# A change to a kernel

A Trainium2 kernel in raw Bass. Each change is traced through the code before it is run; then its result is given, and at the end why.

## The inputs

The reference program's inputs, by name, type and shape:

~~~text
x: float32 [6250, 64]
src: int32 [200000]
dst: int32 [200000]
edge_attr_64: float32 [200000, 64]
L0_gnn_Wl: float32 [64, 64]
L0_gnn_Wr: float32 [64, 64]
L0_gnn_att: float32 [1, 4, 16]
L0_gnn_W1: float32 [64, 128]
L0_gnn_b1: float32 [64]
L0_gnn_W2: float32 [64, 64]
L0_gnn_b2: float32 [64]
L1_gnn_W1: float32 [64, 128]
L1_gnn_b1: float32 [128]
L1_gnn_W2: float32 [128, 64]
L1_gnn_b2: float32 [64]
L1_gnn_bn_gamma: float32 [64]
L1_gnn_bn_beta: float32 [64]
~~~

## The kernel

This version passes the check below. Parts that the changes do not touch are left out, as marked.

~~~python
from contextlib import ExitStack
import numpy as np
import concourse.bass as bass
from concourse import mybir
F32 = mybir.dt.float32
BF16 = mybir.dt.bfloat16
I32 = mybir.dt.int32
ALU = mybir.AluOpType
ACT = mybir.ActivationFunctionType
AX = mybir.AxisListType
P = 128
N, E, D = 6250, 200000, 64
HEADS = 4
DH = D // HEADS
# ... lines 15 to 17 left out
BLOCKS = -(-N // P)
LAST = N - (BLOCKS - 1) * P
# ... lines 20 to 26 left out
GROUP_TILES = 4
GROUP = GROUP_TILES * P
LOG_P, LOG_ROW = 7, 12
ROW = 1 << LOG_ROW
SORT_LOG = LOG_P + LOG_ROW
NODE_BITS = 13
NODE_MASK = (1 << NODE_BITS) - 1
KEY_BIT = 1 << (2 * NODE_BITS + 1)
NO_KEY = float(np.array([KEY_BIT | ((1 << 2 * NODE_BITS) - 1)], np.int32).view(np.float32)[0])
CHUNKS = 13
CHUNK_ROWS = 32
GROUPS = 832
assert GROUPS * GROUP >= 2 * E + BLOCKS * (GROUP - 1) and GROUPS * GROUP <= 1 << SORT_LOG
TILES = GROUPS * GROUP_TILES
CHUNK_GROUPS = GROUPS // CHUNKS
CHUNK_TILES = TILES // CHUNKS
ROW_TILES = CHUNK_TILES // CHUNK_ROWS
SCAN = ROW_TILES * P
STEP_GROUPS = 2
STEP_TILES = STEP_GROUPS * GROUP_TILES
STEP = STEP_TILES * P
STEPS = GROUPS // STEP_GROUPS
CHUNK_STEPS = STEPS // CHUNKS
GATHER_SLOTS = 8
LAG = 4
PAD = GATHER_SLOTS * STEP_TILES
SORTED_STEPS = (1 << SORT_LOG) // STEP
FAR = 8192.0
BIG = 1e30
ACCW = DH + 1
SHIFT = 16384
# ... lines 58 to 61 left out
def load_blocks(eng, tile, dram, sem):
    full = (BLOCKS - 1) * P
    eng.dma_start(tile[:, 0:BLOCKS - 1, :], dram[0:full, :].rearrange("(b p) f -> p b f", p=P)).then_inc(sem, 16)
    eng.dma_start(tile[0:LAST, BLOCKS - 1, :], dram[full:N, :]).then_inc(sem, 16)
def store_blocks(eng, dram, tile, sem):
    full = (BLOCKS - 1) * P
    eng.dma_start(dram[0:full, :].rearrange("(b p) f -> p b f", p=P), tile[:, 0:BLOCKS - 1, :]).then_inc(sem, 16)
    eng.dma_start(dram[full:N, :], tile[0:LAST, BLOCKS - 1, :]).then_inc(sem, 16)
class Chain:
    def __init__(self, eng, sem):
        self.eng, self.sem, self.n = eng, sem, 0
    def link(self, ins):
        self.n += 1
        ins.then_inc(self.sem, 1)
        self.eng.wait_ge(self.sem, self.n)
class Memory:
    pass
def layernorm_steps(m, chain, dve, x, h, square, s_var, s_std, turn):
    chain.link(nc_reduce(dve, m.mean[:, :], x[:, :, :]))
    chain.link(dve.tensor_scalar(m.mean[:, :], m.mean[:, :], 1.0 / D, None, ALU.mult))
    spread = m.mean[:, :].unsqueeze(2).to_broadcast([P, BLOCKS, D])
# ... lines 83 to 92 left out
    spread = m.rstd[:, :].unsqueeze(2).to_broadcast([P, BLOCKS, D])
# ... lines 94 to 96 left out
def build(nc, t, out, stop=None):
    with ExitStack() as whole:
        m = Memory()
        m.nc, m.t, m.out = nc, t, out
        def sb(name, shape, dt, ctx=whole):
            return ctx.enter_context(nc.sbuf_tensor(name, shape, dt))
        def sem(name):
# ... lines 104 to 110 stand in the diff
        m.gr_rows = nc.dram_tensor("gr_rows", (STEPS, P, STEP_TILES * D), F32).ap()
        m.place_rows = nc.dram_tensor("place_rows", (SORTED_STEPS, STEP), BF16).ap()
        m.pen_rows = nc.dram_tensor("pen_rows", (SORTED_STEPS, SCAN), BF16).ap()
        m.h = sb("h_sb", [P, BLOCKS, D], F32)
        m.src = sb("src_sb", [P, EDGE_COLS], I32)
        m.dst = sb("dst_sb", [P, EDGE_COLS], I32)
        m.ident = sb("ident", [P, P], F32)
        m.ident_bf = sb("ident_bf", [P, P], BF16)
        m.ones = sb("ones", [P, P], F32)
        m.iota_row = sb("iota_row", [P, P], F32)
        m.iota_node = sb("iota_node", [P, BLOCKS], F32)
        m.att = sb("att_sb", [P, D], F32)
# ... lines 123 to 134 left out
        m.blk_i = sb("blk_i", [1, GROUPS + (LAG + 2) * STEP_GROUPS], I32)
        m.blk_f = sb("blk_f", [1, GROUPS], F32)
# ... lines 137 to 140 left out
        m.acc = sb("acc", [P, BLOCKS, 3, HEADS * ACCW], F32)
        layer0, keys_ctx = (whole.enter_context(ExitStack()) for _ in range(2))
        m.place = sb("place", [P, TILES + PAD], F32, layer0)
        m.row_of = sb("row_of", [P, TILES + PAD], I32, layer0)
# ... lines 145 to 176 left out
def prepare(m, ctx):
    nc, t, sb, sem, bank = m.nc, m.t, m.sb, m.sem, m.bank
# ... lines 179 to 200 left out
    iota_group = sb("iota_group", [BLOCKS, GROUPS], F32, ctx)
    past = sb("past", [BLOCKS, GROUPS], F32, ctx)
# ... lines 203 to 227 left out
    with nc.Block() as block:
        @block.sync
        def _(sp):
            sp.wait_ge(s_init, 1)
            load_blocks(sp, m.x, t["x"], s_x)
            sp.wait_ge(s_init, 2)
            for dram, tile in ((t["src"], m.src), (t["dst"], m.dst)):
                sp.dma_start(tile[:, 0:FULL_COLS].rearrange("p (g t) -> p g t", t=EDGE_TILES),
                             dram[0:FULL_EDGES].rearrange("(g p t) -> p g t", p=P, t=EDGE_TILES)).then_inc(s_edges, 16)
                sp.dma_start(tile[0:TAIL_PARTS, FULL_COLS:EDGE_COLS],
                             dram[FULL_EDGES:E].rearrange("(p t) -> p t", t=EDGE_TILES)).then_inc(s_edges, 16)
            sp.wait_ge(s_lr, len(rounds))
            store_blocks(sp, m.gr_table, gr, s_grt)
            sp.dma_start(m.gl_table[:, :, :].rearrange("b p f -> p b f"), gl[:, :, :]).then_inc(s_grt, 16)
            sp.wait_ge(s_grt, 48)
        @block.scalar
        def _(act):
            for dram, tile in (
                (t["L0_gnn_Wl"], w_l0[:, 0, :]), (t["L0_gnn_Wr"], w_l0[:, 1, :]),
                (t["L0_gnn_W1"], w1_l0[:, :]), (t["L0_gnn_W2"], w2_l0[:, :]),
                (t["L0_gnn_att"].rearrange("a h d -> a (h d)").to_broadcast([P, D]), m.att[:, :]),
                (t["L0_gnn_b1"].unsqueeze(1), m.b1_l0[:, :]),
                (t["L0_gnn_b2"].unsqueeze(0).to_broadcast([P, D]), m.b2_l0[:, :]),
                (t["L1_gnn_W1"], m.w1_l1[:, :]), (t["L1_gnn_b1"].unsqueeze(1), m.b1_l1[:, :]),
                (t["L1_gnn_W2"], m.w2_l1[:, :]),
                (t["L1_gnn_b2"].unsqueeze(1), m.cols_l1[:, 0:1]),
                (t["L1_gnn_bn_gamma"].unsqueeze(1), m.cols_l1[:, 1:2]),
                (t["L1_gnn_bn_beta"].unsqueeze(1), m.cols_l1[:, 2:3]),
# ... lines 256 to 273 left out
        @block.gpsimd
        def _(pool):
            pool.memset(m.ident[:, :], 0.0).then_inc(s_ident, 1)
            pool.iota(m.iota_row[:, :], [[1, P]], base=0, channel_multiplier=0,
                      allow_small_or_imprecise_dtypes=True).then_inc(s_const, 1)
            pool.iota(m.iota_node[:, :], [[P, BLOCKS]], base=0, channel_multiplier=1,
                      allow_small_or_imprecise_dtypes=True).then_inc(s_const, 1)
            pool.iota(iota_group[:, :], [[1, GROUPS]], base=0, channel_multiplier=0,
                      allow_small_or_imprecise_dtypes=True).then_inc(s_const, 1)
            pool.iota(ordinal[:, :], [[P, GROUP_TILES]], base=0, channel_multiplier=1,
                      allow_small_or_imprecise_dtypes=True).then_inc(s_const, 1)
            pool.iota(pad_key[:, :], [[1, BLOCKS]], base=0, channel_multiplier=0).then_inc(s_const, 1)
            pool.wait_ge(s_ident, 1)
            pool.affine_select(out=m.ident[:, :], in_=m.ident[:, :], compare_op=ALU.not_equal, fill=1.0, base=0,
                               pattern=[[-1, P]], channel_multiplier=1).then_inc(s_ident, 1)
            pool.wait_ge(s_ident, 2)
            pool.tensor_copy(m.ident_bf[:, :], m.ident[:, :]).then_inc(s_const, 1)
            pool.wait_ge(s_span, 1)
            pool.partition_all_reduce(spans[:, :, :].rearrange("p a g -> p (a g)"),
                                      span[:, :, :].rearrange("p a g -> p (a g)"), P,
                                      bass.bass_isa.ReduceOp.max).then_inc(s_spans, 1)
        @block.tensor
        def _(pe):
# ... lines 297 to 322 left out
            half = GROUPS // 2
# ... lines 324 to 327 left out
        @block.vector
        def _(dve):
# ... lines 330 to 333 left out
            dve.memset(src_f[:, :], FAR)
# ... lines 335 to 355 left out
            c.link(dve.tensor_scalar(bias[:, :], m.iota_node[:, :], m.iota_node[:, 0:1], -1.0, ALU.subtract, ALU.mult))
# ... lines 357 to 361 left out
            for b in range(VECTOR_COUNTS):
                c.link(dve.tensor_scalar(junk, src_f[:, :], float(P * (b + 1)), None, ALU.is_lt, ALU.add,
                                         accum_out=below[:, b:b + 1]))
            dve.wait_ge(s_cnt_act, BLOCKS - VECTOR_COUNTS)
            c.link(dve.tensor_scalar(below[:, VECTOR_COUNTS:], below[:, VECTOR_COUNTS:], -0.5, float(EDGE_COLS), ALU.mult,
# ... lines 367 to 383 left out
            c.link(dve.scalar_tensor_tensor(m.shift[:, :], blocks_f[:, 1, :], float(SHIFT + 1), step_f[:, 0:EDGE_GROUPS],
# ... lines 385 to 389 left out
            c.link(dve.tensor_scalar(room[:, :], counts[:, :], -1.0, float(1 << SORT_LOG), ALU.mult, ALU.add))
# ... lines 391 to 399 left out
            c.link(dve.tensor_tensor(unused[:, :, :], ordinal[:, :].unsqueeze(1).to_broadcast([P, BLOCKS, GROUP_TILES]),
                                     room_f[:, :].unsqueeze(2).to_broadcast([P, BLOCKS, GROUP_TILES]), ALU.is_ge))
# ... lines 402 to 405 left out
            c.link(dve.tensor_tensor(pads.rearrange("p (b i) -> p b i", i=GROUP_TILES), unused[:, :, :],
                                     pad_key[:, :].unsqueeze(2).to_broadcast([P, BLOCKS, GROUP_TILES]), ALU.bitwise_or))
# ... lines 408 to 411 left out
            half = GROUPS // 2
            for i in range(2):
                c.link(dve.tensor_scalar(m.blk_f[:, i * half:(i + 1) * half], bank[6 + i][0:1, 0:half],
                                         float(BLOCKS - 1), None, ALU.min))
            dve.memset(m.blk_i[:, GROUPS:], 0)
            c.link(dve.tensor_copy(m.blk_i[:, 0:GROUPS], m.blk_f[:, :]))
def sort(m, ctx):
    nc, sb, sem, bank = m.nc, m.sb, m.sem, m.bank
# ... lines 420 to 423 left out
    s_chain = sem("s_sort_dve")
    s_ready = sem("s_sort_ready")
    s_tr = sem("s_sort_tr")
    s_moved = sem("s_sort_moved")
    turns = 2 * LOG_P
    HALF = ROW // 2
    banks = HALF // 512
    split = 3
    held = []
    with nc.Block() as block:
        @block.gpsimd
        def _(pool):
            pool.iota(bits[:, :], [[0, LOG_P]], base=0, channel_multiplier=1).then_inc(s_num, 1)
        @block.vector
        def _(dve):
            c = Chain(dve, s_chain)
            at = 0
            def one_pass(distance, at, lo=0, n=ROW):
                va, vb = (m.keys[i][:, lo:lo + n].rearrange("p (a two c) -> p two a c", two=2, c=distance)
                          for i in (at, 1 - at))
                dve.tensor_tensor(vb[:, 0], va[:, 0], va[:, 1], ALU.min)
                c.link(dve.tensor_tensor(vb[:, 1], va[:, 0], va[:, 1], ALU.max))
            def one_pass_by_runs(distance, at, run):
                form = "p (a way b two c) -> p way two a b c"
                sizes = dict(way=2, two=2, b=run // (2 * distance), c=distance)
                va, vb = (m.keys[i][:, :].rearrange(form, **sizes) for i in (at, 1 - at))
# ... lines 450 to 453 left out
            def passes(distances, at, lo, n):
                for i, distance in enumerate(distances):
                    one_pass(distance, (at + i) % 2, lo, n)
# ... lines 457 to 464 left out
            for stage in range(1, LOG_ROW):
                for i in reversed(range(stage)):
                    one_pass_by_runs(1 << i, at, 1 << stage)
                    at = 1 - at
            c.link(dve.tensor_scalar(m.keys[at][:, :], m.keys[at][:, :], turn[:, 0:1], None, ALU.mult))
            within = [1 << i for i in reversed(range(LOG_ROW))]
            for stage in range(LOG_ROW, SORT_LOG + 1):
                which = stage - LOG_ROW
                if stage > LOG_ROW:
                    across = [1 << i for i in reversed(range(which))]
                    for half in range(2):
                        dve.wait_ge(s_moved, ((len(held) - 1) * 2 + half + 1) * banks)
                        passes(across, at, half * HALF, HALF)
                        dve.engine_nop().then_inc(s_ready, 1)
                    at = (at + which) % 2
                    held.append(at)
                    at = 1 - at
                    for k in range(banks):
                        dve.wait_ge(s_moved, (len(held) * 2 - 1) * banks + k + 1)
                        va, vb = (m.keys[i][:, :].rearrange("p (two c) -> p two c", two=2)[:, :, 512 * k:512 * (k + 1)]
                                  for i in (at, 1 - at))
# ... lines 486 to 488 left out
                else:
                    one_pass(within[0], at)
                at = 1 - at
                if stage == SORT_LOG:
                    passes(within[1:], at, 0, ROW)
                    at = (at + LOG_ROW - 1) % 2
                else:
                    passes(within[1:-split], at, 0, ROW)
                    at = (at + LOG_ROW - 1 - split) % 2
                    for half in range(2):
                        passes(within[-split:], at, half * HALF, HALF)
                        done = m.keys[(at + split) % 2][:, half * HALF:(half + 1) * HALF]
                        c.link(dve.tensor_scalar(done, done, turn[:, which + 1:which + 2], None, ALU.mult))
                        dve.engine_nop().then_inc(s_ready, 1)
                    at = (at + split) % 2
                    held.append(at)
                    at = 1 - at
            m.sorted_in = at
        @block.tensor
        def _(pe):
            for n in range(turns):
                for half in range(2):
                    pe.wait_ge(s_ready, 2 * n + half + 1)
                    for k in range(half * banks, (half + 1) * banks):
                        for i in range(4):
                            j = 4 * k + i
                            last = pe.transpose(bank[k][:, i * P:(i + 1) * P], m.keys[held[n]][:, j * P:(j + 1) * P],
                                                m.ident[:, :])
                        last.then_inc(s_tr, 1)
        @block.scalar
        def _(act):
            for n in range(turns):
                for k in range(2 * banks):
                    act.wait_ge(s_tr, n * 2 * banks + k + 1)
                    nc.scalar.copy(m.keys[1 - held[n]][:, 512 * k:512 * (k + 1)], bank[k][:, :]).then_inc(s_moved, 1)
    return m.sorted_in
def decode(m, ctx, final):
    nc, sb, sem, bank = m.nc, m.sb, m.sem, m.bank
    keys, spare = m.keys[final], m.keys[1 - final]
    seg = sb("seg", [P, ROW], F32, ctx)
    seg_i = sb("seg_i", [P, ROW], I32, ctx)
    place_r = sb("place_r", [P, ROW], BF16, ctx)
    pen_r = sb("pen_r", [P, ROW], BF16, ctx)
# ... lines 532 to 537 stand in the diff
    s_place_r, s_pen_r = sem("s_place_r"), sem("s_pen_r")
    s_rows = sem("s_dec_rows")
    s_tr = sem("s_dec_tr")
    s_moved = sem("s_dec_moved")
    squares = ROW // P
    rows = TILES // squares
    def tile_view(tile, k):
        return tile[:, 0:TILES].rearrange("p (r j) -> p j r", j=squares)[:, 4 * k:4 * k + 4, :]
    with nc.Block() as block:
        @block.sync
        def _(sp):
            sp.wait_ge(s_seg, 1)
            sp.dma_start(before[1:P, :], seg[0:P - 1, ROW - 1:ROW]).then_inc(s_before, 16)
            sp.wait_ge(s_place_r, 1)
            sp.dma_start(m.place_rows[:, :].rearrange("(p s) c -> p (s c)", p=P), place_r[:, :]).then_inc(s_rows, 16)
            sp.wait_ge(s_pen_r, 1)
            sp.dma_start(m.pen_rows[:, :].rearrange("(p s) c -> p (s c)", p=P), pen_r[:, :]).then_inc(s_rows, 16)
            sp.wait_ge(s_rows, 32)
        @block.tensor
        def _(pe):
            for k in range(8):
                for i in range(4):
                    j = 4 * k + i
                    last = pe.transpose(bank[k][:, i * P:(i + 1) * P], keys[:, j * P:(j + 1) * P], m.ident[:, :])
                last.then_inc(s_tr, 1)
        @block.scalar
        def _(act):
            for k in range(8):
                act.wait_ge(s_tr, k + 1)
                squares4 = bank[k][:, :].rearrange("p (j r) -> p j r", j=4)[:, :, 0:rows]
                nc.scalar.copy(tile_view(key_t, k), squares4).then_inc(s_moved, 1)
        @block.vector
        def _(dve):
# ... lines 571 to 573 left out
            c.link(dve.tensor_single_scalar(seg_i[:, :], key, NODE_MASK, ALU.bitwise_and))
            c.link(dve.tensor_scalar(pad_f[:, :], seg_i[:, :], float(NODE_MASK), None, ALU.is_equal))
            c.link(dve.tensor_scalar(seg_i[:, :], key, NODE_BITS, NODE_MASK, ALU.logical_shift_right, ALU.bitwise_and))
            dve.scalar_tensor_tensor(seg[:, :], seg_i[:, :], 2.0, pad_f[:, :], ALU.mult, ALU.add).then_inc(s_seg, 1)
            c.link(dve.tensor_single_scalar(seg_i[:, :], seg_i[:, :], P - 1, ALU.bitwise_and))
            dve.scalar_tensor_tensor(place_r[:, :], pad_f[:, :], FAR, seg_i[:, :], ALU.mult, ALU.add).then_inc(s_place_r, 1)
            dve.wait_ge(s_seg, 1)
            dve.wait_ge(s_place_r, 1)
            c.link(dve.tensor_tensor(pad_f[:, 1:ROW], seg[:, 1:ROW], seg[:, 0:ROW - 1], ALU.not_equal))
            dve.wait_ge(s_before, 16)
            c.link(dve.tensor_tensor(pad_f[:, 0:1], seg[:, 0:1], before[:, :], ALU.not_equal))
            dve.tensor_scalar(pen_r[:, :], pad_f[:, :], -BIG, None, ALU.mult).then_inc(s_pen_r, 1)
            dve.wait_ge(s_moved, 8)
            dve.wait_ge(s_pen_r, 1)
# ... lines 588 to 595 stand in the diff
            c.link(dve.memset(m.row_of[:, TILES:TILES + PAD], 0))
def attention(m, ctx):
    nc, sb, sem, bank = m.nc, m.sb, m.sem, m.bank
    U = GATHER_SLOTS
    V = 4
    outer = CHUNK_STEPS // U
    SW = STEP_TILES * D
    PAIRS = STEP_TILES * HEADS
    rows = [sb(f"rows{k}", [P, STEP_TILES, D], F32, ctx) for k in range(U)]
    rows2 = [sb(f"rows_again{k}", [P, STEP_TILES, D], F32, ctx) for k in range(V)]
    place_b = [sb(f"place_b{k}", [P, STEP], BF16, ctx) for k in range(V)]
    hot_t = [sb(f"hot_t{k}", [P, STEP], F32, ctx) for k in range(LAG)]
    gl_s = [sb(f"gl_step{k}", [P, STEP_GROUPS, D], F32, ctx) for k in range(U)]
    hot2 = [sb(f"hot_sum{k}", [P, STEP_TILES, P], BF16, ctx) for k in range(LAG)]
    fore = sb("fore", [P, SCAN], F32, ctx)
    z, leaky = (fore[:, i * SW:(i + 1) * SW].rearrange("p (g f) -> p g f", f=D) for i in range(2))
    wide = sb("wide", [P, SW + STEP_TILES * HEADS * ACCW], F32, ctx)
    top = wide[:, 0:SCAN]
    weighed = wide[:, 0:SW].rearrange("p (g f) -> p g f", f=D)
    rest = wide[:, SW:].rearrange("p (g w) -> p g w", g=STEP_TILES)
    terms = sb("terms", [P, PAIRS, ACCW], F32, ctx)
    parts = [sb(f"parts{k}", [P, STEP_TILES, 3, HEADS * ACCW], BF16, ctx) for k in range(LAG)]
# ... lines 618 to 626 left out
    link = sb("link", [1, HEADS, CHUNK_ROWS], F32, ctx)
# ... lines 628 to 637 left out
    s_gath = [sem(f"s_gath{k}") for k in range(U)]
    s_store = [sem(f"s_store{k}") for k in range(U)]
    s_load = [sem(f"s_load{k}") for k in range(V)]
    s_place = [sem(f"s_place{k}") for k in range(V)]
    s_gl = [sem(f"s_gl{k}") for k in range(U)]
    s_hot = sem("s_hot")
    s_hi, s_rest, s_mid, s_parts = sem("s_hi"), sem("s_rest"), sem("s_mid"), sem("s_parts")
    s_step = sem("s_step")
    s_z, s_leaky, s_weighed = sem("s_z"), sem("s_leaky"), sem("s_weighed")
# ... lines 647 to 666 left out
            self.sum = c >= 1
    def loop(part, body):
        for i in range(outer):
            body(part, part.c * outer + i, i == 0)
    def walk(turn):
        for c in range(CHUNKS + 1):
# ... lines 673 to 678 stand in the diff
    with nc.Block() as block:
        @block.gpsimd
        def _(pool):
            def body(j):
                for k in range(U):
                    q = U * j + k
                    at_least(pool, s_store[k], j * 16)
                    at_least(pool, s_z, q - U + 1)
                    pool.sem_inc(s_pool, 1)
                    for g in range(STEP_TILES):
                        tile = q * STEP_TILES + g
                        pool.indirect_dma_start(rows[k][:, g, :], None, m.gr_table[:, :],
                                                bass.IndirectOffsetOnAxis(m.row_of[:, tile:tile + 1], 0)
                                                ).then_inc(s_gath[k], 16)
            for j in range(CHUNKS * outer):
                body(j)
        @block.tensor
        def _(pe):
            def left(slot, loads):
                pe.wait_ge(s_gl[slot], loads * 16 * STEP_GROUPS)
                for g in range(STEP_TILES):
                    last = pe.matmul(bank[slot % LAG][:, g * D:(g + 1) * D], hot_t[slot % LAG][:, g * P:(g + 1) * P],
                                     gl_s[slot][:, g // GROUP_TILES, :], start=True, stop=True)
                return last
            def scatter(slot):
                for g in range(STEP_TILES):
                    last = pe.matmul(sums_of(slot, g // GROUP_TILES), hot2[slot][:, g, :],
                                     parts[slot][:, g, :, :].rearrange("p w f -> p (w f)"),
                                     start=g % GROUP_TILES == 0, stop=g % GROUP_TILES == GROUP_TILES - 1)
                return last
            def body(part, j, first):
                for k in range(U):
                    q = U * j + k
                    if part.sum:
                        pe.wait_ge(s_parts, q - CHUNK_STEPS + 1)
                    else:
                        pe.wait_ge(s_hot, q + LAG + 1)
                    if part.score:
                        last = left((k + LAG) % U, j + (k + LAG) // U + 1)
                    if part.sum:
                        last = scatter(k % LAG)
# ... lines 720 to 748 left out
            for q in range(LAG):
# ... lines 750 to 759 left out
        @block.scalar
        def _(act):
            def load_pens(c):
                for h in range(HEADS):
                    act.dma_start(pen_s[h * CHUNK_ROWS:(h + 1) * CHUNK_ROWS, 0:SCAN],
                                  m.pen_rows[bass.ds(c * CHUNK_ROWS, CHUNK_ROWS), :]).then_inc(s_pens, 16)
            load_pens(0)
            def load_place(q, slot):
                at_least(act, s_hot, q - V + 1)
                act.dma_start(place_b[slot][:, :], m.place_rows[bass.ds(q, 1), :].to_broadcast([P, STEP])
                              ).then_inc(s_place[slot], 16)
            def load_left(q, slot):
                for i in range(STEP_GROUPS):
                    blk = act.value_load(m.blk_i[0:1, bass.ds(q * STEP_GROUPS + i, 1)], min_val=0, max_val=BLOCKS - 1)
                    act.dma_start(gl_s[slot][:, i, :], m.gl_table[bass.ds(blk, 1), :, :].rearrange("b p f -> p (b f)")
                                  ).then_inc(s_gl[slot], 16)
            def load_again(r):
                at_least(act, s_terms, r - V + 1)
                act.dma_start(rows2[r % V][:, :, :].rearrange("p g f -> p (g f)"),
                              m.gr_rows[bass.ds(r, 1), :, :].rearrange("q p f -> p (q f)")).then_inc(s_load[r % V], 16)
            def keep(q, loads):
                act.wait_ge(s_gath[q % U], loads)
                act.dma_start(m.gr_rows[bass.ds(q, 1), :, :].rearrange("q p f -> p (q f)"),
                              rows[q % U][:, :, :].rearrange("p g f -> p (g f)")).then_inc(s_store[q % U], 16)
            for q in range(LAG + 2):
                load_place(q, q % V)
                load_left(q, q)
            def body(part, j, first):
                for k in range(U):
                    q, r = U * j + k, U * j + k - CHUNK_STEPS
                    if part.score:
                        load_place(q + LAG + 2, (k + LAG + 2) % V)
                        load_left(q + LAG + 2, (k + LAG + 2) % U)
                        keep(q, (j + 1) * 16 * STEP_TILES)
# ... lines 794 to 796 left out
                    nc.scalar.copy(parts[k % LAG][:, :, 0, :], terms_by_tile).then_inc(s_hi, 1)
                    act.wait_ge(s_rest, r + 1)
                    nc.scalar.copy(parts[k % LAG][:, :, 1, :], rest[:, :, :]).then_inc(s_mid, 1)
                    if (r + V) // CHUNK_STEPS == r // CHUNK_STEPS:
                        load_again(r + V)
            def turn(part):
# ... lines 803 to 806 left out
                for k in range(U):
# ... lines 808 to 822 left out
                if c + 1 < CHUNKS:
                    load_pens(c + 1)
                act.wait_ge(s_back_ps, c + 1)
                out, in_ = half_of_weights(0)
                nc.scalar.copy(out, in_).then_inc(s_weights_act, 1)
            walk(turn)
            act.wait_ge(s_pens, CHUNKS * 16 * HEADS)
            for q in range(STEPS + LAG + 2 - V, STEPS + LAG + 2):
                act.wait_ge(s_place[q % V], (q // V + 1) * 16)
                act.wait_ge(s_gl[q % U], (q // U + 1) * 16 * STEP_GROUPS)
# ... lines 833 to 840 stand in the diff
                                  ).then_inc(s_hot, 1)
            def accumulate(r, slot, i):
                blk = dve.value_load(m.blk_i[0:1, bass.ds(r * STEP_GROUPS + i, 1)], min_val=0, max_val=BLOCKS - 1)
                sums = m.acc[:, bass.ds(blk, 1), :, :].rearrange("p b w f -> p (b w f)")
                at_least(dve, s_acc, STEP_GROUPS * r + i)
                dve.tensor_tensor(sums, sums, sums_of(slot, i), ALU.add).then_inc(s_acc, 1)
            def body(part, j, first):
                for k in range(U):
                    q, r = U * j + k, U * j + k - CHUNK_STEPS
                    add = part.sum and not (first and k < LAG)
                    tile = q * STEP_TILES - part.c * CHUNK_TILES
                    dve.wait_ge(s_step, q + 1)
                    if part.score:
                        dve.wait_ge(s_gath[k], (j + 1) * 16 * STEP_TILES)
                        dve.tensor_tensor(z[:, :, :], bank[k % LAG][:, 0:SW].rearrange("p (g f) -> p g f", f=D),
                                          rows[k][:, :, :], ALU.add).then_inc(s_z, 1)
                    if part.sum:
                        weight = weights[:, bass.ds(tile, STEP_TILES), :].rearrange("p g h -> p (g h)")
                        dve.wait_ge(s_load[k % V], place_loads(j - outer, k))
                        dve.tensor_tensor(terms[:, :, 0:DH],
                                          rows2[k % V][:, :, :].rearrange("p g (h f) -> p (g h) f", f=DH),
                                          weight.unsqueeze(2).to_broadcast([P, PAIRS, DH]), ALU.mult)
                        dve.tensor_copy(terms[:, :, DH:ACCW], weight.unsqueeze(2)).then_inc(s_terms, 1)
                    if add:
                        accumulate(r - LAG, k % LAG, 0)
                    if part.score:
                        hot_of(q + LAG, k % LAG, (k + LAG) % V, place_loads(j, k + LAG))
                        dve.wait_ge(s_z, q + 1)
                        dve.scalar_tensor_tensor(leaky[:, :, :], z[:, :, :], SLOPE, z[:, :, :], ALU.mult,
                                                 ALU.max).then_inc(s_leaky, 1)
                    if add:
                        accumulate(r - LAG, k % LAG, 1)
                    if part.sum:
# ... lines 874 to 884 stand in the diff
                                          ).then_inc(s_parts, 1)
                    if part.score:
                        dve.wait_ge(s_weighed, q + 1)
                        dve.sem_inc(s_dve_wait, 1)
                        nc_reduce(dve, scores[:, bass.ds(tile, STEP_TILES), :].rearrange("p g h -> p (g h)"),
                                  weighed[:, :, :].rearrange("p g (h f) -> p (g h) f", f=DH)).then_inc(s_score, 1)
            def scan(part):
# ... lines 892 to 914 left out
                chain.link(dve.tensor_scalar(same[:, :], ahead[:, :, 1], 0.0, None, ALU.is_equal))
# ... lines 916 to 921 left out
                if part.sum:
                    chain.link(dve.tensor_tensor(newer[:, :], latest[:, :, 0], back[:, :, 0], ALU.max))
                    chain.link(dve.tensor_tensor(newer[:, :], latest[:, :, 0], newer[:, :], ALU.subtract))
                    chain.link(dve.tensor_copy(again[:, HEADS:HEADS + 1], m.place[0:1, bass.ds(c * CHUNK_TILES, 1)]))
# ... lines 926 to 939 left out
                if part.sum:
                    blk = dve.value_load(m.blk_i[0:1, bass.ds(c * CHUNK_GROUPS, 1)], min_val=0, max_val=BLOCKS - 1)
                    chain.link(dve.tensor_scalar(is_node[:, :], m.iota_node[:, 0:1], again_all[:, HEADS:HEADS + 1], None,
                                                 ALU.is_equal))
# ... lines 944 to 946 left out
                    sums = m.acc[:, bass.ds(blk, 1), :, :].rearrange("p b w (h f) -> p (b w) h f", f=ACCW)
                    chain.link(dve.tensor_tensor(sums, sums, factor[:, :].unsqueeze(1).unsqueeze(3).to_broadcast(
                        [P, 3, HEADS, ACCW]), ALU.mult))
                dve.wait_ge(s_back_ps, c + 1)
                out, in_ = half_of_weights(1)
                dve.tensor_copy(out, in_).then_inc(s_weights_dve, 1)
# ... lines 953 to 958 stand in the diff
            dve.memset(link[:, :, :], -BIG)
            chain.link(dve.memset(inits[:, :, :], -BIG))
            for q in range(LAG):
                hot_of(q, q, q % V, (q // V + 1) * 16)
            def turn(part):
                c = part.c
                loop(part, body)
                if part.sum:
                    for i in range(LAG):
                        dve.wait_ge(s_step, c * CHUNK_STEPS + CHUNK_STEPS + i + 1)
                        for g in range(STEP_GROUPS):
                            accumulate((c - 1) * CHUNK_STEPS + CHUNK_STEPS - LAG + i, i, g)
# ... lines 971 to 974 left out
def attention_nodes(m, ctx):
    nc, sb, sem, bank = m.nc, m.sb, m.sem, m.bank
# ... lines 977 to 992 left out
    with nc.Block() as block:
        @block.gpsimd
        def _(pool):
            pool.iota(m.nodes[:, :], [[1, BLOCKS * P]], base=0, channel_multiplier=0,
                      allow_small_or_imprecise_dtypes=True).then_inc(s_layer1, 1)
            pool.memset(m.agg[:, :, :, :], 0.0).then_inc(s_layer1, 1)
            pool.tensor_copy(m.dst_f[:, :], m.dst[:, :]).then_inc(s_layer1, 1)
            pool.wait_ge(s_layer1, 3)
        @block.sync
        def _(sp):
            sp.wait_ge(s_preset, 1)
            load_blocks(sp, m.x, m.t["x"], s_x)
            sp.wait_ge(s_h2, 1)
            store_blocks(sp, m.h2_table, m.h, s_stored)
            sp.wait_ge(s_stored, 32)
        @block.tensor
        def _(pe):
# ... lines 1010 to 1042 left out
        @block.scalar
        def _(act):
            def move(r):
                n = rounds[r][1]
                if r >= 2:
                    act.wait_ge(s_hid_ps, r - 1)
                act.wait_ge(s_in_ps, r + 1)
                nc.scalar.copy(mixed_t[r % 2][:, 0:n * P], bank[r % 2][0:D, 0:n * P]).then_inc(s_in, 1)
                nc.scalar.copy(normed_t[r % 2][:, 0:n * P], bank[6 + r % 2][0:D, 0:n * P]).then_inc(s_in, 1)
            def gelu(r):
                n = rounds[r][1]
                act.wait_ge(s_hid_ps, r + 1)
                if r >= 2:
                    act.wait_ge(s_out_ps, r - 1)
                nc.scalar.activation(hidden_t[r % 2][:, 0:n * P], bank[2 + r % 2][0:D, 0:n * P], ACT.Gelu,
                                     bias=m.b1_l0[:, :]).then_inc(s_hid, 1)
            for r in range(len(rounds) + 1):
                if r < len(rounds):
                    move(r)
                if r >= 1:
                    gelu(r - 1)
            act.wait_ge(s_var, 1)
            nc.scalar.activation(m.rstd[:, :], m.var[:, :], ACT.Sqrt).then_inc(s_std, 1)
        @block.vector
        def _(dve):
            chain = Chain(dve, s_chain)
            by_head = m.acc[:, :, 0, :].rearrange("p b (h w) -> p b h w", w=ACCW)
            dve.memset(m.x[:, BLOCKS - 1, :], 0.0).then_inc(s_preset, 1)
            for w in (2, 1):
                chain.link(dve.tensor_tensor(m.acc[:, :, w - 1, :], m.acc[:, :, w - 1, :], m.acc[:, :, w, :], ALU.add))
            chain.link(dve.tensor_scalar(share[:, :].rearrange("p (b h) -> p b h", h=HEADS), by_head[:, :, :, DH], 1e-16, None,
                                         ALU.add))
            chain.link(dve.reciprocal(share[:, :], share[:, :]))
            dve.tensor_tensor(mixed[:, :, :].rearrange("p b (h f) -> p b h f", f=DH), by_head[:, :, :, 0:DH],
                              share[:, :].rearrange("p (b h) -> p b h", h=HEADS).unsqueeze(3).to_broadcast(
                                  [P, BLOCKS, HEADS, DH]), ALU.mult).then_inc(s_mixed, 1)
            dve.wait_ge(s_x, 32)
            chain.link(dve.tensor_tensor(m.x[:, :, :], m.x[:, :, :],
                                         m.b2_l0[:, :].unsqueeze(1).to_broadcast([P, BLOCKS, D]), ALU.add))
            for r, (b, n) in enumerate(rounds):
                dve.wait_ge(s_out_ps, r + 1)
                dve.tensor_tensor(m.x[:, b:b + n, :], m.x[:, b:b + n, :],
                                  bank[4 + r % 2][:, 0:n * D].rearrange("p (b f) -> p b f", f=D), ALU.add
                                  ).then_inc(s_add, 1)
            dve.wait_ge(s_add, len(rounds))
            layernorm_steps(m, chain, dve, m.x, m.h, mixed, s_var, s_std, 1).then_inc(s_h2, 1)
def messages(m, ctx):
    nc, sb, sem, bank = m.nc, m.sb, m.sem, m.bank
    attrs = m.t["edge_attr_64"]
    U, V = 6, 3
    HALF = EDGE_TILES // 2
    HALVES = 2 * EDGE_GROUPS
    SW = HALF * D
    rows = [sb(f"message{k}", [P, HALF, D], F32, ctx) for k in range(U)]
# ... lines 1097 to 1101 left out
    s_gath = [sem(f"s_edge_gath{k}") for k in range(U)]
# ... lines 1103 to 1110 left out
    def steps_before(eng, g):
        return eng.value_load(m.step_of[0:1, g:g + 1], min_val=0, max_val=BLOCKS * EDGE_GROUPS)
    def message_of(h):
        return bank[4 + h % 2][:, 0:SW].rearrange("p (t f) -> p t f", f=D)
    with nc.Block() as block:
        @block.gpsimd
        def _(pool):
            for h in range(HALVES):
                k = h % U
                at_least(pool, s_message, h - U + 1)
                pool.sem_inc(s_pool, 1)
                for e in range(HALF):
                    tile = h * HALF + e
                    pool.indirect_dma_start(rows[k][:, e, :], None, m.h2_table[:, :],
                                            bass.IndirectOffsetOnAxis(m.src[:, tile:tile + 1], 0)).then_inc(s_gath[k], 16)
        @block.sync
        def _(sp):
            full = attrs[0:FULL_EDGES, :].rearrange("(g p t) f -> g p (t f)", p=P, t=EDGE_TILES)
            tail = attrs[FULL_EDGES:E, :].rearrange("(p t) f -> p (t f)", t=EDGE_TILES)
            for g in range(EDGE_GROUPS):
                k = g % V
                at_least(sp, s_message, 2 * (g - V + 1))
                if g == EDGE_GROUPS - 1:
                    sp.dma_start(edge[k][0:TAIL_PARTS, :, :, :].rearrange("p a t f -> p (a t f)"), tail).then_inc(s_edge[k], 16)
                else:
                    sp.dma_start(edge[k][:, :, :, :].rearrange("p a t f -> p (a t f)"),
                                 full[g:g + 1, :, :].rearrange("g p f -> p (g f)")).then_inc(s_edge[k], 16)
        @block.tensor
        def _(pe):
            def scatter(out, one_hot, h, first, last):
                for e in range(HALF):
                    done = pe.matmul(out[:, 0:3 * D], one_hot[:, e, :], parts[h % 4][:, e, :, :].rearrange("p w f -> p (w f)"),
                                     start=first and e == 0, stop=last and e == HALF - 1)
                return done
            before = steps_before(pe, 0)
            for g in range(EDGE_GROUPS):
                end = steps_before(pe, g + 1)
                pe.wait_ge(s_parts, 2 * g + 1)
                scatter(bank[g % 2], hot[2 * g % 4], 2 * g, True, False)
                pe.wait_ge(s_parts, 2 * g + 2)
                scatter(bank[g % 2], hot[(2 * g + 1) % 4], 2 * g + 1, False, True).then_inc(s_first_ps, 1)
                with pe.If_lt(pe.to_reg(before), pe.to_reg(end)), pe.Fori(before, end) as r:
                    pe.wait_ge(s_hot, r + 1)
                    scatter(bank[2], hot_more[:, 0, :, :], 2 * g, True, False)
                    scatter(bank[2], hot_more[:, 1, :, :], 2 * g + 1, False, True).then_inc(s_sum_ps, 1)
                before = end
        @block.scalar
        def _(act):
            for h in range(HALVES):
                act.wait_ge(s_message, h + 1)
                nc.scalar.copy(parts[h % 4][:, :, 0, :], message_of(h)).then_inc(s_hi, 1)
                act.wait_ge(s_rest, h + 1)
                nc.scalar.copy(parts[h % 4][:, :, 1, :], message_of(h)).then_inc(s_mid, 1)
        @block.vector
        def _(dve):
            def hot_of(out, numbers, to, n):
                return dve.tensor_tensor(out, numbers.unsqueeze(1).to_broadcast([P, n, P]),
                                         to.unsqueeze(2).to_broadcast([P, n, P]), ALU.is_equal)
            def add_first(g, steps):
                blk = dve.value_load(m.first_of[0:1, g:g + 1], min_val=0, max_val=BLOCKS - 1)
                sums = m.agg[:, bass.ds(blk, 1), :, :].rearrange("p b w f -> p (b w f)")
# ... lines 1172 to 1174 left out
            dve.tensor_copy(bank[3][:, 0:P], m.iota_row[:, :]).then_inc(s_rel, 1)
            to_first = m.dst_f[:, :].rearrange("p (g t) -> p g t", t=EDGE_TILES)
            dve.tensor_tensor(to_first, to_first,
                              m.first_all[:, :].unsqueeze(2).to_broadcast([P, EDGE_GROUPS, EDGE_TILES]),
# ... lines 1179 to 1182 left out
            for g in range(EDGE_GROUPS):
                for way in range(2):
# ... lines 1185 to 1188 left out
                    dve.wait_ge(s_gath[k], (h // U + 1) * 16 * HALF)
# ... lines 1190 to 1198 left out
                with dve.If_lt(dve.to_reg(before), dve.to_reg(end)):
                    moved = dve.value_load(m.shift[0:1, g:g + 1], min_val=SHIFT - BLOCKS * EDGE_GROUPS,
                                           max_val=SHIFT + BLOCKS)
                    with dve.Fori(before, end) as r:
                        blk = nc.s_assert_within(r + moved - SHIFT, 0, BLOCKS - 1, skip_runtime_bounds_check_because=
# ... lines 1204 to 1214 left out
def message_nodes(m, ctx):
    nc, sb, sem, bank = m.nc, m.sb, m.sem, m.bank
# ... lines 1217 to 1234 left out
    with nc.Block() as block:
        @block.tensor
        def _(pe):
# ... lines 1238 to 1275 left out
        def _(act):
            def move(r):
                n = rounds[r][1]
                if r >= 2:
                    act.wait_ge(s_hid_ps, r - 1)
                act.wait_ge(s_in_ps, r + 1)
                nc.scalar.copy(agg_t[r % 2][:, 0:n * P], bank[r % 2][0:D, 0:n * P]).then_inc(s_in, 1)
            def result(r):
                b, n = rounds[r]
                act.wait_ge(s_y_ps, r + 1)
                cols = slice(b * P, min((b + n) * P, N))
                nc.scalar.activation(y[:, cols], bank[4 + r % 2][0:D, 0:cols.stop - cols.start], ACT.Identity,
                                     bias=m.cols_l1[:, 0:1], accum_out=part[:, r:r + 1]).then_inc(s_y, 1)
            for r in range(len(rounds) + 2):
                if r < len(rounds):
                    move(r)
                if r >= 2:
                    result(r - 2)
            act.wait_ge(s_mean, 1)
            nc.scalar.activation(square, y[:, 0:N], ACT.Square, bias=stats[:, 0:1], accum_out=stats[:, 1:2]
                                 ).then_inc(s_square, 1)
            act.wait_ge(s_var, 1)
            nc.scalar.activation(stats[:, 2:3], stats[:, 1:2], ACT.Sqrt).then_inc(s_std, 1)
        @block.vector
        def _(dve):
# ... lines 1301 to 1315 left out
            dve.tensor_scalar(stats[:, 1:2], stats[:, 1:2], 1.0 / N, BN_EPS, ALU.mult, ALU.add).then_inc(s_var, 1)
# ... lines 1317 to 1332 left out
        def _(sp):
            sp.wait_ge(s_add, len(turns))
            store_blocks(sp, m.out, m.x, s_out)
            sp.wait_ge(s_out, 32)
# ... lines 1337 to 1352 left out
~~~

## The check

Each version is built for the chip and then run in the instruction-level simulator with its race detector on. The run must end, and the outputs must be finite and agree with the reference within bounds. A version can fail by a data race, a semaphore race, a deadlock, NaN or inf, wrong values, a read of memory that it has not written, or a refusal by the build. The simulator fills memory that was never written with NaN and refuses most reads of bytes that still belong to an earlier tile.

## Change 1, to the kernel above

~~~diff
--- before.py
+++ after.py
@@ -104,7 +104,10 @@
             return whole.enter_context(nc.semaphore(name))
         m.sb, m.sem = sb, sem
         m.s_pool = sem("s_pool")
-        m.bank = [whole.enter_context(nc.psum_tensor(f"bank{i}", [P, 512], F32)) for i in range(8)]
+        m.bank = [whole.enter_context(nc.psum_tensor(f"bank{i}", [P, 512], F32)) for i in range(4)]
+        m.pair = whole.enter_context(nc.psum_tensor("pair", [P, 2, 512], F32))
+        m.bank += [m.pair[:, i, :] for i in range(2)]
+        m.bank += [whole.enter_context(nc.psum_tensor(f"bank{i}", [P, 512], F32)) for i in range(6, 8)]
         m.gr_table = nc.dram_tensor("gr_table", (N, D), F32).ap()
         m.h2_table = nc.dram_tensor("h2_table", (N, D), F32).ap()
         m.gl_table = nc.dram_tensor("gl_table", (BLOCKS, P, D), F32).ap()
@@ -532,6 +535,7 @@
     pad_f = spare
     before = sb("before", [P, 1], F32, ctx)
     key_t = sb("key_t", [P, TILES], F32, ctx)
+    pad_row = sb("pad_row", [P, 1], F32, ctx)
     s_chain = sem("s_dec_dve")
     s_seg = sem("s_seg")
     s_before = sem("s_before")
@@ -588,8 +592,11 @@
             key = key_t[:, :].bitcast(I32)
             pad_t, place = seg_i[:, 0:TILES], spare[:, 0:TILES].bitcast(I32)
             c.link(dve.tensor_single_scalar(pad_t, key, NODE_MASK, ALU.bitwise_and))
-            c.link(dve.tensor_scalar(m.row_of[:, 0:TILES], pad_t, float(N - 1), None, ALU.min))
             c.link(dve.tensor_scalar(m.place[:, 0:TILES], pad_t, float(NODE_MASK), FAR, ALU.is_equal, ALU.mult))
+            c.link(dve.tensor_scalar(pad_row[:, :], m.iota_node[:, 0:1], float(N // P) / FAR, -float(NODE_MASK) / FAR, ALU.mult,
+                                     ALU.add))
+            c.link(dve.scalar_tensor_tensor(m.row_of[:, 0:TILES], m.place[:, 0:TILES], pad_row[:, 0:1], pad_t, ALU.mult,
+                                            ALU.add))
             c.link(dve.tensor_scalar(place, key, NODE_BITS, P - 1, ALU.logical_shift_right, ALU.bitwise_and))
             c.link(dve.tensor_tensor(m.place[:, 0:TILES], m.place[:, 0:TILES], place, ALU.add))
             dve.memset(m.place[:, TILES:TILES + PAD], 0.0)
@@ -673,6 +680,9 @@
             turn(Part(c))
     def sums_of(slot, i):
         return bank[4 + slot][:, i * 3 * HEADS * ACCW:(i + 1) * 3 * HEADS * ACCW]
+    spare = STEP_GROUPS * 3 * HEADS * ACCW
+    iota_ps = m.pair[:, :, spare:spare + P // 2]
+    att_ps = m.pair[:, :, spare + P // 2:spare + (P + D) // 2]
     terms_by_tile = terms[:, :, :].rearrange("p (g h) w -> p g (h w)", h=HEADS)
     def place_loads(j, k):
         return (j * (U // V) + k // V + 1) * 16
@@ -833,8 +843,8 @@
         @block.vector
         def _(dve):
             chain = Chain(dve, s_chain)
-            att = m.att[:, :].unsqueeze(1).to_broadcast([P, STEP_TILES, D])
-            places = m.iota_row[:, :].unsqueeze(1).to_broadcast([P, STEP_TILES, P])
+            att = att_ps.unsqueeze(1).to_broadcast([P, STEP_TILES, 2, D // 2])
+            places = iota_ps.unsqueeze(1).to_broadcast([P, STEP_TILES, 2, P // 2])
             def hot_of(q, slot, place_slot, loads):
                 dve.wait_ge(s_place[place_slot], loads)
                 dve.tensor_scalar(hot_t[slot][:, :], place_b[place_slot][:, :], m.iota_node[:, 0:1], None, ALU.is_equal
@@ -874,11 +884,14 @@
                         dve.wait_ge(s_hi, r + 1)
                         dve.tensor_tensor(rest[:, :, :], terms_by_tile, parts[k % LAG][:, :, 0, :], ALU.subtract
                                           ).then_inc(s_rest, 1)
-                        at = m.place[:, bass.ds(r * STEP_TILES, STEP_TILES)].unsqueeze(2).to_broadcast([P, STEP_TILES, P])
-                        dve.tensor_tensor(hot2[k % LAG][:, :, :], places, at, ALU.is_equal)
+                        at = m.place[:, bass.ds(r * STEP_TILES, STEP_TILES)].unsqueeze(2).unsqueeze(3).to_broadcast(
+                            [P, STEP_TILES, 2, P // 2])
+                        dve.tensor_tensor(hot2[k % LAG][:, :, :].rearrange("p g (b n) -> p g b n", b=2), places, at, ALU.is_equal)
                     if part.score:
                         dve.wait_ge(s_leaky, q + 1)
-                        dve.tensor_tensor(weighed[:, :, :], leaky[:, :, :], att, ALU.mult).then_inc(s_weighed, 1)
+                        dve.tensor_tensor(weighed[:, :, :].rearrange("p g (b f) -> p g b f", b=2),
+                                          leaky[:, :, :].rearrange("p g (b f) -> p g b f", b=2), att, ALU.mult
+                                          ).then_inc(s_weighed, 1)
                     if part.sum:
                         dve.wait_ge(s_mid, r + 1)
                         dve.tensor_tensor(parts[k % LAG][:, :, 2, :], rest[:, :, :], parts[k % LAG][:, :, 1, :], ALU.subtract
@@ -953,6 +966,8 @@
                 dve.wait_ge(s_weights_dve, c + 1)
                 dve.wait_ge(s_weights_act, c + 1)
             chain.link(dve.memset(m.acc[:, :, :, :], 0.0))
+            chain.link(dve.tensor_copy(iota_ps, m.iota_row[:, :].rearrange("p (b n) -> p b n", b=2)))
+            chain.link(dve.tensor_copy(att_ps, m.att[:, :].rearrange("p (b f) -> p b f", b=2)))
             dve.memset(pen_s[:, SCAN:SCAN + 1], 0.0)
             dve.memset(least[:, :, :], -BIG)
             dve.memset(latest[:, :, :], -BIG)
~~~

### Trace

1. The hunks in order.
 - `build`: banks 4 and 5 become views `m.pair[:, i, :]` of one [P, 2, 512] F32 PSUM tensor; banks 0-3, 6 and 7 stay separate.
 - `decode`: a new `pad_row` [P, 1] F32. `m.row_of` is now `place * pad_row + pad_t` instead of a `min`, and is computed after the first write of `m.place`.
 - `attention` names: `spare` = 2·3·4·17 = 408, `iota_ps` = columns 408:472 of both halves of the pair, `att_ps` = columns 472:504 of both.
 - `att` and `places` now broadcast from PSUM in a (2, half) form.
 - The `hot2` and `weighed` instructions are reshaped to match. No semaphore is added.
 - Two linked `tensor_copy` fill `iota_ps` and `att_ps` before the walk.

2. PSUM space: four banks, then 2·512·4 = 4096 bytes, then two banks, is eight banks of 2 KiB. `bank[4][:, a:b]` and `bank[4 + r % 2][0:D, 0:n * P]` slice a [P, 512] view just as they sliced the tensor. The largest printed use is 512 columns, so no view is overrun.

3. Is `pad_row` right? With N // P = 48 and p = `m.iota_node[:, 0:1]`, it is (48p − 8191)/8192, exact because 8192 is a power of two. For a pad, `m.place` holds 8192, so the product is 48p − 8191, and adding `pad_t` = 8191 gives 48p. Row p = 0 gives 0, p = 64 gives 3072, p = 127 gives 6096, all below 6250. For a real edge `m.place` is 0 and the row is `pad_t`, the node in the low bits of the key. Every intermediate is an integer below 2^24 and `c.link` waits after each instruction, so the rows are legal.

4. Do the changed pad rows alter a result? A pad's segment is `seg_i * 2 + pad_f`, which keeps it apart from real edges, and its place is at least 8192, so its one-hot row in `hot2` is zero. The gathered row is finite `gr` data. Nothing printed lets it reach a sum.

5. Columns of the spare space: `sums_of(slot, 1)` ends at 2·204 = 408 and `att_ps` ends at 504, under 512. `iota_ps` has 64 columns per half and two halves, so 128; `att_ps` has 2·32 = 64 = D. Bytes are disjoint from the sums.

6. Operand rules. `places` is [P, 8, 2, 64], three free dimensions; the passing `sums` by `factor` multiply of shape [P, 3, HEADS, ACCW] already has that rank. `hot2` takes `places` from PSUM and `at` from SBUF; `weighed` takes `leaky` from SBUF and `att` from PSUM. Each has one tensor input from PSUM, the limit that the Trainium skill (PSUM page) sets for VectorE. The copies write F32, a 4-byte dtype. The split of `n` into (b n) matches the layout of `m.iota_row` and of `att`, so values are right when first written.

7. First write before first read: both copies are `chain.link`ed ahead of `walk`, and the priming `left` matmuls write banks `slot % LAG`, which are 0-3. The fill of banks 4 and 5 does not meet them.

8. Does the matmul's `start=True` in bank 4 destroy the constants? It clears written bits across the bank, not data, and `scatter` addresses columns below 408 only. Data of 408:504 survive those matmuls.

9. Can TensorE write bank 4 or 5 while VectorE reads them? Take c = 1, whose first q is 32 and r = 0. VectorE at r = 0 reads `iota_ps` for `hot2[0]`, later reads `att_ps` for `weighed`, then increments `s_parts` to 1. TensorE at q = 32 has `pe.wait_ge(s_parts, q - CHUNK_STEPS + 1)`, that is 1; it passes, and `scatter(0)` issues eight matmuls into `bank[4]`. Meanwhile VectorE does the reduce and goes to q = 33.

10. What must VectorE wait for at q = 33 before it reads the pair? The lines are `dve.wait_ge(s_step, 34)`, `s_gath`, `s_load`, then `s_place`, `s_z`, `s_hi`, and `s_leaky` ahead of `weighed`. Of these only `s_step` can carry TensorE's progress. Its increments stand in lines left out, but the consumer shows the lag: at r VectorE accumulates `sums_of` of r − LAG under `s_step >= q + 1`, and the tail accumulates step CHUNK_STEPS − LAG + i under `c * CHUNK_STEPS + CHUNK_STEPS + i + 1`. So a value q + 1 stands for the scatter of r − 4, and TensorE's body q takes it to q + 5. The scatter of r = 0 would bring it to 37, while VectorE at q = 33 needs 34.

11. Does another chain close it? `s_hi` and `s_mid` come from ScalarE, which follows `s_rest` and the terms. `s_gath` and `s_load` follow DMAs. `s_acc` and `s_z` come from VectorE itself. None names the scatter of r = 0. So `hot2[1]` (read of columns 408:472 in both halves) and `scatter(0)` (write of bank 4) have no order. At q = 34, `scatter(1)` in bank 5 meets the reads of r = 2 the same way. A middle trip, r = 16 with slot 0, repeats it, and every fourth pair of steps does so until the end of the last sum chunk, where `hot2` still reads.

12. Do disjoint columns excuse it? The Trainium skill (PSUM page) states that TensorE write against VectorE read in one bank and the same 32-partition quadrant collides even at disjoint columns, raising an error and returning wrong data. Both accesses cover all 128 partitions, so all four quadrants are shared. In the old code `places` and `att` lay in SBUF, and VectorE's only read of banks 4-7 in the loop was `accumulate`, a slot whose next scatter waits for a later `s_parts`. The new reads lack that separation.

13. The remaining place: the scan's transposes and `half_of_weights` write some PSUM banks in lines left out. Whether they reach columns 408:504 of banks 4 and 5, where the constants have no second fill, cannot be settled. If they did, values would be wrong from chunk 1 on.

14. Weighing: shapes, addresses, rows and build rules hold. The unordered read of banks 4 and 5 against `scatter` recurs from the first sum steps and no printed wait closes it. Overwriting by the scan is possible but unseen. The forecast is a PSUM bank conflict reported as a data race in chunk 1.

Verdict before the run: it fails with a data race (chance of passing: 14 in 100).

### Result

The version failed with a data race.

~~~text
PsumBankConflict: PSUM bank conflict (core 0): DVE READ(pair) and the earlier PE WRITE(pair) both use PSUM bank 4, partitions 0-31, and nothing orders them: the earlier instruction is PE instruction #913 and engine DVE is only synchronized with PE instructions through #897.
Prior Instruction I-14066 :  PE Matmult out=[dt.float32@pair_set+204:[[1024, 128], [1, 204]]] in=[dt.bfloat16@parts0_set+1428:[[1632, 128], [1, 204]], dt.bfloat16@hot_sum0_set+896:[[1024, 128], [1, 128]]] start_tensor_calc=False stop_tensor_calc=True tile_size=(128, 128) tile_position=(0, 0)  update:S[s_step]++1
Current Instruction I-38383 : DVE TensorTensor out=[dt.bfloat16@hot_sum1_set:[[1024, 128], [1, 1024]]] in=[dt.float32@pair_set+408:[[1024, 128], [0, 8], [512, 2], [1, 64]], dt.float32@place_set+8:[[3392, 128], [1, 8], [0, 2], [0, 64]]] op=AluOpType.is_equal 
~~~

## Trying a fix

Steps 9 to 11 found it: PE #913, scatter(0), ends s_step at 37; DVE's hot_sum1 read at q = 33 waits only for 34. Wait for q + LAG there. Step 13's overwrite is likely, as left fills banks 0-3: refill each turn.

~~~diff
--- before.py
+++ after.py
@@ -885,4 +885,5 @@
                         dve.tensor_tensor(rest[:, :, :], terms_by_tile, parts[k % LAG][:, :, 0, :], ALU.subtract
                                           ).then_inc(s_rest, 1)
+                        dve.wait_ge(s_step, q + LAG)
                         at = m.place[:, bass.ds(r * STEP_TILES, STEP_TILES)].unsqueeze(2).unsqueeze(3).to_broadcast(
                             [P, STEP_TILES, 2, P // 2])
@@ -967,6 +968,4 @@
                 dve.wait_ge(s_weights_act, c + 1)
             chain.link(dve.memset(m.acc[:, :, :, :], 0.0))
-            chain.link(dve.tensor_copy(iota_ps, m.iota_row[:, :].rearrange("p (b n) -> p b n", b=2)))
-            chain.link(dve.tensor_copy(att_ps, m.att[:, :].rearrange("p (b f) -> p b f", b=2)))
             dve.memset(pen_s[:, SCAN:SCAN + 1], 0.0)
             dve.memset(least[:, :, :], -BIG)
@@ -978,4 +977,6 @@
             def turn(part):
                 c = part.c
+                chain.link(dve.tensor_copy(iota_ps, m.iota_row[:, :].rearrange("p (b n) -> p b n", b=2)))
+                chain.link(dve.tensor_copy(att_ps, m.att[:, :].rearrange("p (b f) -> p b f", b=2)))
                 loop(part, body)
                 if part.sum:
~~~

At q the new wait covers PE body q - 1, so scatter(r - 1) is over, and scatter(r) waits for s_parts of step r: both reads are fenced. Body q - 1 needs only VectorE's step q - 1, so no cycle arises. The refill follows the waits on s_back_ps and s_weights_act. The main risk is a left-out scan access to banks 4 and 5 that those waits do not cover; it seems unlikely. Chance of passing: 79 in 100.

The patched version passed the check.

The pass confirms that the wait at `q + LAG` closes the conflict; the patched version was not run on a chip. It cures the fault with more order than needed: at k % LAG 0 and 3 it waits for a scatter outside banks 4 and 5. That overlap is lost. The refill rests on left-out lines, untested alone. "Body q - 1 needs only VectorE's step q - 1" is false: `left` also waits for `s_gl`. That the patched run ended shows that no cycle arose.

## Why change 1 failed

Deciding rule, from the Trainium skill's PSUM page: TensorE write against VectorE read in one bank and quadrant collides even at disjoint columns. Overlap on a chip would raise an error and return wrong data. In the old kernel these reads lay in SBUF, and `accumulate` read a slot before the `s_parts` that allows its next scatter.

The trace in hindsight. The forecast was right, by the right cause: steps 9 to 12, above all step 11's "`hot2[1]` (read of columns 408:472 in both halves) and `scatter(0)`".

Step 3 has a false phrase: "Every intermediate is an integer below 2^24". `pad_row` is (48p − 8191)/8192, for example −8191/8192 at p = 0; it is an exact fraction, and the product with 8192 is the integer.

Step 10 inferred the `s_step` lag from the consumer, and step 11's ScalarE chain passes through left-out lines. The message confirms that nothing ordered the pair and that the scatter increments `s_step`.

Step 13's doubt about the scan overwriting the constants stays open: the patched version refills them at the start of each turn, and no run kept the single fill with the new wait. Its claim that `half_of_weights` writes PSUM is unsupported: the printed copies wait for `s_back_ps` and raise `s_weights_act` and `s_weights_dve`, which points to reads of PSUM into the weights.

To carry over. When data move into unused columns of a PSUM bank that another engine still uses, check each new read or write against every access of another engine to that bank and quadrant, not only against overlapping columns, and find the waits that order them.
